# A change to a kernel

A Trainium2 kernel in Tile for eight cores. Each change is traced through the code before it is run; then its result is given, and at the end why.

## The inputs

From the reference program:

~~~python
kernel_name = 'mk_decoder_preln_d1_seqx_r4_0d1588'
~~~

The reference program's inputs, by name, type and shape, before any split over the cores:

~~~text
x: bfloat16 [4, 512, 256]
ctx_1024: bfloat16 [4, 512, 256]
fside_Bx1xSxS2_0: bfloat16 [4, 1, 512, 512]
L0_attn_Wq: bfloat16 [256, 256]
L0_attn_Wk: bfloat16 [256, 256]
L0_attn_Wv: bfloat16 [256, 256]
L0_attn_q_gamma: bfloat16 [16]
L0_attn_q_beta: bfloat16 [16]
L0_attn_k_gamma: bfloat16 [16]
L0_attn_k_beta: bfloat16 [16]
L0_attn_Wo: bfloat16 [256, 256]
L0_attn_bo: bfloat16 [256]
L0_xattn_Wq: bfloat16 [1024, 256]
L0_xattn_Wk: bfloat16 [1024, 256]
L0_xattn_Wv: bfloat16 [1024, 256]
L0_xattn_Wo: bfloat16 [256, 1024]
L0_ffn_gate_w: bfloat16 [256, 8]
L0_ffn_gate_up_w: bfloat16 [8, 256, 1024]
L0_ffn_down_w: bfloat16 [8, 512, 256]
~~~

## The kernel

This version passes the check below. Lines that stand in the diff are not repeated here, as marked.

~~~python
import math
import numpy as np
import ml_dtypes
import concourse.bass as bass
import concourse.tile as tile
from concourse import mybir
from concourse.kernels.custom_comms.mesh import tile_mesh_allgather_device
F32 = mybir.dt.float32
BF = mybir.dt.bfloat16
U32 = mybir.dt.uint32
ALU = mybir.AluOpType
ACTF = mybir.ActivationFunctionType
AX = mybir.AxisListType
S, D, H, HD = 512, 256, 16, 16
EPS = 1e-5
SLOT_TILES = [[0, 3, 1, 2], [1, 2, 0, 3]]
def input_shard_spec():
    b = ("core_a", "core_b")
    return {
        "x": (b, None, None),
        "ctx_1024": (b, None, None),
        "fside_Bx1xSxS2_0": (b, None, None, None),
    }
def _host_tables():
    pos = np.arange(S, dtype=np.float32)[:, None]
    di = np.arange(0, HD, 2, dtype=np.float32) / HD
    theta = pos * np.exp(-di * math.log(10000.0)).astype(np.float32)
    cos = np.repeat(np.cos(theta), 2, axis=1)
# ... lines 29 to 391 stand in the diff
~~~

## The check

Each version is built for the chip and then run in the instruction-level simulator with its race detector on. The run must end, and the outputs must be finite and agree with the reference within bounds. A version can fail by a data race, a semaphore race, a deadlock, NaN or inf, wrong values, a read of memory that it has not written, or a refusal by the build. The simulator fills memory that was never written with NaN and refuses most reads of bytes that still belong to an earlier tile. Tile gives a tile its slot at its first write; tiles of one tag take their slots in the order in which the code first writes them, while other ready work may be reordered; a deadlock over slots is found when the kernel is built.

## Change 1, to the kernel above

~~~diff
--- before.py
+++ after.py
@@ -29,363 +29,369 @@
     sin = np.repeat(np.sin(theta), 2, axis=1)
     sgn = np.concatenate([-np.ones(8), np.ones(8)]).astype(np.float32)[None, :]
     cs = np.stack([cos, sin * sgn], axis=1)
-    rope = np.zeros((2, 128, 4, 2, HD), np.float32)
+    t = np.zeros((2, 128, 4 * 2 * HD + 2), np.float32)
     for h in range(2):
-        for s, t in enumerate(SLOT_TILES[h]):
-            rope[h, :, s] = cs[t * 128:(t + 1) * 128]
-    sel = np.zeros((2, 128, 2), np.float32)
-    sel[0, :, 1] = 1.0
-    sel[1, :, 0] = 1.0
-    return rope.reshape(2 * 128, -1), sel.reshape(2 * 128, 2)
+        t[h, :, :128] = np.stack([cs[k * 128:(k + 1) * 128] for k in SLOT_TILES[h]], axis=1).reshape(128, 128)
+    t[1, :, 128] = 1.0
+    t[0, :, 129] = 1.0
+    return t.reshape(256, -1)
 def kernel(tc, ins, outs):
     nc = tc.nc
     V, A, G, T, SY = nc.vector, nc.scalar, nc.gpsimd, nc.tensor, nc.sync
     x_d = ins["x"][0]
     ctx_d = ins["ctx_1024"][0]
     mask_d = ins["fside_Bx1xSxS2_0"][0, 0]
-    rope_np, sel_np = _host_tables()
-    rope_c = nc.inline_tensor(rope_np, name="rope_c")
-    sel_c = nc.inline_tensor(sel_np, name="sel_c")
-    ident_c = nc.inline_tensor(np.eye(128).astype(ml_dtypes.bfloat16), name="ident_c")
-    tri_c = nc.inline_tensor(np.triu(np.ones((128, 128))).astype(ml_dtypes.bfloat16), name="tri_c")
+    bf = ml_dtypes.bfloat16
+    tab_c = nc.inline_tensor(_host_tables(), name="tab_c")
+    chead = np.eye(128) - np.kron(np.eye(8), np.full((16, 16), 1 / 16.0))
+    cst_c = nc.inline_tensor(np.concatenate([np.eye(128), chead, np.triu(np.ones((128, 128)))], 1).astype(bf), name="cst_c")
     iota_c = nc.inline_tensor(np.tile(np.arange(8, dtype=np.float32), (128, 1)), name="iota_c")
+    A.preload_act_table_set("natural_log_exp_and_others")
     h = SY.partition_id() % 2
     offs = [h * 128, (3 - h) * 128, (1 - h) * 128, (2 + h) * 128]
     ha = A.partition_id() % 2
     offa = [ha * 128, (3 - ha) * 128, (1 - ha) * 128, (2 + ha) * 128]
-    with tc.sbuf_pool(name="const", bufs=1) as cp, tc.sbuf_pool(name="work", bufs=2) as wp:
-        epst = cp.tile([128, 1], F32, name="epst")
-        G.memset(epst[:], EPS)
-        A.preload_act_table_set("natural_log_exp_and_others")
+    with tc.sbuf_pool(name="const", bufs=1) as cp, tc.sbuf_pool(name="work", bufs=2) as wp, \
+            tc.psum_pool(name="ps", bufs=2) as pp:
+        def ps_s():
+            return pp.tile([128, 2, 512], F32, name="s")
         xs = cp.tile([128, 4, D], BF, name="xs")
-        for s in range(4):
-            A.dma_start(out=xs[:, s, :], in_=x_d[bass.ds(offa[s], 128), :])
-        ident = cp.tile([128, 128], BF, name="ident")
-        G.dma_start(out=ident[:], in_=ident_c[:, :])
-        rope = cp.tile([128, 4, 2, HD], F32, name="rope")
-        A.dma_start(out=rope[:].rearrange("p a b c -> p (a b c)"), in_=rope_c[bass.ds(ha * 128, 128), :])
-        sel = cp.tile([128, 2], F32, name="sel")
-        A.dma_start(out=sel[:], in_=sel_c[bass.ds(ha * 128, 128), :])
+        cst = cp.tile([128, 3, 128], BF, name="cst")
+        wn = [cp.tile([128, 2, D], BF, name="wn%d" % i) for i in range(3)]
+        tab = cp.tile([128, 130], F32, name="tab")
         gb = cp.tile([128, 4, HD], BF, name="gb")
-        for i, n in enumerate(["L0_attn_q_gamma", "L0_attn_q_beta", "L0_attn_k_gamma", "L0_attn_k_beta"]):
+        bo = cp.tile([128, D], BF, name="bo")
+        iota = cp.tile([128, 8], F32, name="iota")
+        gw = cp.tile([128, 2, 8], BF, name="gw")
+        SY.dma_start(out=xs[:, 0, :], in_=x_d[bass.ds(offs[0], 128), :])
+        A.dma_start(out=xs[:, 2, :], in_=x_d[bass.ds(offa[2], 128), :])
+        G.dma_start(out=cst[:].rearrange("p a b -> p (a b)"), in_=cst_c[:, :])
+        def load_w(eng, i, n):
+            eng.dma_start(out=wn[i][:], in_=ins[n][:, :].rearrange("(t p) d -> p t d", p=128))
+        load_w(SY, 0, "L0_attn_Wk")
+        load_w(A, 2, "L0_attn_Wq")
+        load_w(G, 1, "L0_attn_Wv")
+        SY.dma_start(out=xs[:, 1, :], in_=x_d[bass.ds(offs[1], 128), :])
+        A.dma_start(out=xs[:, 3, :], in_=x_d[bass.ds(offa[3], 128), :])
+        A.dma_start(out=tab[:], in_=tab_c[bass.ds(ha * 128, 128), :])
+        for i, n in enumerate(["L0_attn_k_gamma", "L0_attn_k_beta", "L0_attn_q_gamma", "L0_attn_q_beta"]):
             G.dma_start(out=gb[:, i, :], in_=ins[n][:].unsqueeze(0).to_broadcast([128, HD]))
-        bo = cp.tile([128, D], BF, name="bo")
         G.dma_start(out=bo[:], in_=ins["L0_attn_bo"][:].unsqueeze(0).to_broadcast([128, D]))
-        tri = cp.tile([128, 128], BF, name="tri")
-        G.dma_start(out=tri[:], in_=tri_c[:, :])
-        iota = cp.tile([128, 8], F32, name="iota")
         G.dma_start(out=iota[:], in_=iota_c[:, :])
+        G.dma_start(out=gw[:], in_=ins["L0_ffn_gate_w"][:, :].rearrange("(k p) e -> p k e", p=128))
         def load_t(name, ap, rows, cols):
             t = cp.tile([128, cols // 128, rows], BF, name=name)
             SY.dma_start_transpose(out=t[:], in_=ap)
             return t
-        wqT = load_t("wqT", ins["L0_attn_Wq"][:, :], D, D)
-        wkT = load_t("wkT", ins["L0_attn_Wk"][:, :], D, D)
-        wvT = load_t("wvT", ins["L0_attn_Wv"][:, :], D, D)
         ctxT = load_t("ctxT", ctx_d, S, D)
         xwkT = load_t("xwkT", ins["L0_xattn_Wk"][:, :], 1024, D)
         xwvT = load_t("xwvT", ins["L0_xattn_Wv"][:, :], 1024, D)
-        woT = load_t("woT", ins["L0_attn_Wo"][:, :], D, D)
         mT = cp.tile([128, 4, 256], BF, name="mT")
         for s in range(2):
             SY.dma_start_transpose(out=mT[:, :, s * 128:(s + 1) * 128], in_=mask_d[bass.ds(offs[s], 128), :])
+        woT = load_t("woT", ins["L0_attn_Wo"][:, :], D, D)
         xwqT = load_t("xwqT", ins["L0_xattn_Wq"][:, :], 1024, D)
         xwoT = load_t("xwoT", ins["L0_xattn_Wo"][:, :], D, 1024)
-        gw = cp.tile([128, 2, 8], BF, name="gw")
-        SY.dma_start(out=gw[:], in_=ins["L0_ffn_gate_w"][:, :].rearrange("(k p) e -> p k e", p=128))
         wgu = cp.tile([128, 8, 2, 1024], BF, name="wgu")
         wdn = cp.tile([128, 8, 4, D], BF, name="wdn")
         for e in range(8):
             SY.dma_start(out=wgu[:, e], in_=ins["L0_ffn_gate_up_w"][e].rearrange("(k p) f -> p k f", p=128))
             SY.dma_start(out=wdn[:, e], in_=ins["L0_ffn_down_w"][e].rearrange("(k p) d -> p k d", p=128))
-        for w in (wqT, wkT):
-            mw = wp.tile([128, 2, H], F32, name="mw")
-            wv = w[:].rearrange("p k (h i) -> p k h i", i=HD)
-            V.tensor_reduce(out=mw[:], in_=wv, axis=AX.X, op=ALU.add)
-            V.tensor_scalar(out=mw[:], in0=mw[:], scalar1=1.0 / HD, scalar2=None, op0=ALU.mult)
-            V.tensor_tensor(out=wv, in0=wv, in1=mw[:].unsqueeze(3).to_broadcast([128, 2, H, HD]), op=ALU.subtract)
-        T1 = cp.tile([128, 2, 4, HD], BF, name="T1")
-        T2 = cp.tile([128, 2, 4, HD], BF, name="T2")
-        T3 = cp.tile([128, 2, 4, HD], F32, name="T3")
-        T3p = cp.tile([128, 2, 4, 4, 32], BF, name="T3p")
-        T3T = cp.tile([128, 2, 4, 128], BF, name="T3T")
+        ident, tri = cst[:, 0], cst[:, 2]
+        sel = tab[:, 128:130]
+        wT = cp.tile([128, 2, 768], BF, name="wT")
+        for kd in range(2):
+            ps = ps_s()
+            for i in range(3):
+                for ot in range(2):
+                    c = i * 256 + ot * 128
+                    T.matmul(ps[:, c // 512, c % 512:c % 512 + 128], wn[i][:, ot, kd * 128:(kd + 1) * 128], cst[:, 0 if i == 1 else 1], start=True, stop=True)
+            A.copy(out=wT[:, kd, :], in_=ps[:].rearrange("p a b -> p (a b)")[:, 0:768])
+        rope = tab[:, 0:128].rearrange("p (s c i) -> p s c i", s=4, c=2)
+        T1 = cp.tile([128, 4, 2, HD], BF, name="T1")
+        T2 = cp.tile([128, 4, 2, HD], BF, name="T2")
+        T3 = cp.tile([128, 4, 2, HD], F32, name="T3")
+        T3b = cp.tile([128, 4, 2, HD], F32, name="T3b")
+        T3p = cp.tile([128, 6, 4, 32], BF, name="T3p")
+        T3T = cp.tile([128, 6, 128], BF, name="T3T")
         G.memset(T3p[:], 0.0)
         cosv, sinv = rope[:, :, 0, :], rope[:, :, 1, :]
-        tmp = cp.tile([128, 4, HD], F32, name="ttmp")
-        def perm(ap3):
-            return ap3
         for i in range(2):
             gam, bet = gb[:, 2 * i, :], gb[:, 2 * i + 1, :]
-            gb4 = gam.unsqueeze(1).to_broadcast([128, 4, HD])
-            bb4 = bet.unsqueeze(1).to_broadcast([128, 4, HD])
-            G.tensor_tensor(out=T1[:, i], in0=cosv, in1=gb4, op=ALU.mult)
+            b4 = [128, 4, HD]
+            G.tensor_tensor(out=T1[:, :, i], in0=cosv, in1=gam.unsqueeze(1).to_broadcast(b4), op=ALU.mult)
             for half in range(2):
                 lo = slice(8 * half, 8 * half + 8)
                 gp = gam.rearrange("p (a two) -> p a two", two=2)[:, :, 1 - half].unsqueeze(1).to_broadcast([128, 4, 8])
                 bp = bet.rearrange("p (a two) -> p a two", two=2)[:, :, 1 - half].unsqueeze(1).to_broadcast([128, 4, 8])
-                G.tensor_tensor(out=T2[:, i, :, lo], in0=sinv[:, :, lo], in1=gp, op=ALU.mult)
-                G.tensor_tensor(out=tmp[:, :, lo], in0=sinv[:, :, lo], in1=bp, op=ALU.mult)
-            G.tensor_tensor(out=T3[:, i], in0=cosv, in1=bb4, op=ALU.mult)
-            G.tensor_tensor(out=T3[:, i], in0=T3[:, i], in1=tmp[:], op=ALU.add)
-            for j in range(4):
-                G.tensor_copy(out=T3p[:, i, :, j, 0:HD], in_=T3[:, i])
-        xnT = cp.tile([128, 2, S], BF, name="xnT")
-        kT = cp.tile([128, 4, 5, 128], BF, name="kT")
-        qT = cp.tile([128, 4, 3, 128], BF, name="qT")
-        vaug = cp.tile([128, 6, H, HD + 1], BF, name="vaug")
-        qkp = cp.tile([128, 6, H, 32], BF, name="qkp")
-        G.memset(qkp[:], 0.0)
-        G.memset(vaug[:, :, :, HD:HD + 1], 1.0)
-        em = cp.tile([128, 4, 256], BF, name="em")
+                G.tensor_tensor(out=T2[:, :, i, lo], in0=sinv[:, :, lo], in1=gp, op=ALU.mult)
+                G.tensor_tensor(out=T3b[:, :, i, lo], in0=sinv[:, :, lo], in1=bp, op=ALU.mult)
+            G.tensor_tensor(out=T3[:, :, i], in0=cosv, in1=bet.unsqueeze(1).to_broadcast(b4), op=ALU.mult)
+        G.tensor_tensor(out=T3[:], in0=T3[:], in1=T3b[:], op=ALU.add)
+        G.tensor_copy(out=T3p[:, 0:4, :, 0:HD], in_=T3[:, :, 0].unsqueeze(2).to_broadcast([128, 4, 4, HD]))
+        for dup in range(2):
+            G.tensor_copy(out=T3p[:, 4:6, :, dup * HD:(dup + 1) * HD], in_=T3[:, 0:2, 1].unsqueeze(2).to_broadcast([128, 2, 4, HD]))
+        pt = pp.tile([128, 8, 128], BF, name="t")
+        for u in range(6):
+            T.transpose(pt[:, u, :], T3p[:, u].rearrange("p j i -> p (j i)"), ident)
+        A.copy(out=T3T[:], in_=pt[:, 0:6])
+        kT = cp.tile([128, 4, 4, 128], BF, name="kT")
+        qT = cp.tile([128, 4, 2, 128], BF, name="qT")
+        vaug = cp.tile([128, 5, H, HD + 1], BF, name="vaug")
+        G.memset(vaug[:, 0:3, :, HD:HD + 1], 1.0)
+        G.tensor_copy(out=vaug[:, 3, :, HD], in_=sel[:, 1:2].to_broadcast([128, H]))
+        G.tensor_copy(out=vaug[:, 4, :, HD], in_=sel[:, 0:1].to_broadcast([128, H]))
+        xb = cp.tile([128, 2, D], F32, name="xb")
+        def stats(src):
+            st = wp.tile([128, 6], F32, name="st")
+            mv = wp.tile([128, 2], F32, name="mv")
+            rs = wp.tile([128, 2], F32, name="rs")
+            V.bn_stats(out=st[:], in_=src)
+            V.bn_aggr(out=mv[:], in_=st[:])
+            G.tensor_scalar(out=rs[:, 0:1], in0=mv[:, 1:2], scalar1=EPS, scalar2=-0.5, op0=ALU.add, op1=ALU.pow)
+            return mv, rs
+        def transpose_evac(dst, src):
+            pt = pp.tile([128, 2, 128], BF, name="t")
+            for k in range(2):
+                T.transpose(pt[:, k, :], src[:, k * 128:(k + 1) * 128], ident)
+            V.tensor_copy(out=dst, in_=pt[:])
+        def phase_a(s):
+            mv, rs = stats(xs[:, s, :])
+            G.tensor_scalar(out=rs[:, 1:2], in0=mv[:, 1:2], scalar1=EPS, scalar2=EPS, op0=ALU.add, op1=ALU.mult)
+            xc = wp.tile([128, D], BF, name="xc")
+            V.tensor_scalar(out=xc[:], in0=xs[:, s, :], scalar1=mv[:, 0:1], scalar2=None, op0=ALU.subtract)
+            xcT = wp.tile([128, 2, 128], BF, name="xcT")
+            transpose_evac(xcT[:], xc)
+            ps = ps_s()
+            for k in range(2):
+                T.matmul(ps[:, 0, :], xcT[:, k, :], wT[:, k, 0:512], start=(k == 0), stop=(k == 1))
+            n = 2 if s < 2 else 1
+            if n == 2:
+                for k in range(2):
+                    T.matmul(ps[:, 1, 0:256], xcT[:, k, :], wT[:, k, 512:768], start=(k == 0), stop=(k == 1))
+            qk = ps[:, 0:n, 0:256].rearrange("p n (h i) -> p n h i", i=HD)
+            sq = wp.tile([128, n, H, HD], BF, name="sq")
+            A.activation(out=sq[:], in_=qk, func=ACTF.Square)
+            ss = wp.tile([128, n, H], F32, name="ss")
+            V.tensor_reduce(out=ss[:], in_=sq[:], axis=AX.X, op=ALU.add)
+            A.activation(out=ss[:], in_=ss[:], func=ACTF.Ln, scale=1.0 / HD, bias=rs[:, 1:2])
+            A.activation(out=ss[:], in_=ss[:], func=ACTF.Exp, scale=-0.5)
+            vv = ps[:, 0, 256:512].rearrange("p (h i) -> p h i", i=HD)
+            if s >= 2:
+                rm = wp.tile([128, 1], F32, name="rm")
+                G.tensor_tensor(out=rm[:], in0=rs[:, 0:1], in1=sel[:, s - 2:s - 1], op=ALU.mult)
+                A.activation(out=vaug[:, 4 if s == 2 else 3, :, 0:HD], in_=vv, func=ACTF.Copy, scale=rm[:, 0:1])
+            if s < 3:
+                A.activation(out=vaug[:, s, :, 0:HD], in_=vv, func=ACTF.Copy, scale=rs[:, 0:1])
+            qn = wp.tile([128, n, H, HD], BF, name="qn")
+            V.tensor_tensor(out=qn[:], in0=qk, in1=ss[:].unsqueeze(3).to_broadcast([128, n, H, HD]), op=ALU.mult)
+            kp = wp.tile([128, H, 32], BF, name="kp")
+            qp = wp.tile([128, 2, H, HD], BF, name="qp")
+            for i in range(n):
+                d1 = kp[:, :, 0:HD] if i == 0 else qp[:, 0]
+                V.tensor_tensor(out=d1, in0=qn[:, i], in1=T1[:, s, i].unsqueeze(1).to_broadcast([128, H, HD]), op=ALU.mult)
+                for half in range(2):
+                    lo = slice(8 * half, 8 * half + 8)
+                    d2 = kp[:, :, HD + 8 * half:HD + 8 * half + 8] if i == 0 else qp[:, 1, :, lo]
+                    V.tensor_tensor(
+                        out=d2,
+                        in0=qn[:, i].rearrange("p h (a two) -> p h a two", two=2)[:, :, :, 1 - half],
+                        in1=T2[:, s, i, lo].unsqueeze(1).to_broadcast([128, H, 8]), op=ALU.mult)
+            ptk = pp.tile([128, 4, 128], BF, name="t")
+            for g in range(4):
+                T.transpose(ptk[:, g, :], kp[:, 4 * g:4 * g + 4, :].rearrange("p j i -> p (j i)"), ident)
+            V.tensor_tensor(out=kT[:, :, s, :], in0=ptk[:], in1=T3T[:, s].unsqueeze(1).to_broadcast([128, 4, 128]), op=ALU.add)
+            if n == 2:
+                qq = wp.tile([128, H, 2, HD], BF, name="qq")
+                for dup in range(2):
+                    V.tensor_tensor(out=qq[:, :, dup, :], in0=qp[:, 0], in1=qp[:, 1], op=ALU.add)
+                ptq = pp.tile([128, 4, 128], BF, name="t")
+                for g in range(4):
+                    T.transpose(ptq[:, g, :], qq[:, 4 * g:4 * g + 4].rearrange("p j c i -> p (j c i)"), ident)
+                V.tensor_tensor(out=qT[:, :, s, :], in0=ptq[:], in1=T3T[:, 4 + s].unsqueeze(1).to_broadcast([128, 4, 128]), op=ALU.add)
+                G.tensor_tensor(out=xb[:, s], in0=xs[:, s, :], in1=bo[:], op=ALU.add)
+        rz1 = cp.tile([128, 2, H], F32, name="rz1")
+        rzx = cp.tile([128, 2, H], F32, name="rzx")
+        BLOCKS = [[(0, 0, True), (2, 4, False)], [(0, 0, False), (1, 1, True), (2, 2, False), (3, 3, False)]]
+        def self_attn(qs):
+            blocks = BLOCKS[qs]
+            nb = len(blocks)
+            ng = 4 // nb
+            po = pp.tile([128, H, HD + 1], F32, name="o")
+            first = True
+            for gp in range(4 // ng):
+                for jp in range(2):
+                    ps = ps_s()
+                    pv = ps[:].rearrange("p j (g b q) -> p j g b q", g=ng, b=nb)
+                    pb = wp.tile([128, 2, ng, nb, 128], BF, name="pb%d" % qs, bufs=3)
+                    for gg in range(ng):
+                        for b, (ks, vs, diag) in enumerate(blocks):
+                            for jj in range(2):
+                                r = 32 * (2 * jp + jj)
+                                g = gp * ng + gg
+                                T.matmul(pv[:, jj, gg, b, :], kT[r:r + 32, g, ks, :], qT[r:r + 32, g, qs, :], start=True, stop=True, tile_position=(r, 0))
+                    A.activation(out=pb[:].rearrange("p j g b q -> p (j g b q)"), in_=ps[:].rearrange("p a b -> p (a b)"), func=ACTF.Exp, scale=0.25)
+                    for b, (ks, vs, diag) in enumerate(blocks):
+                        if diag:
+                            w = pb[:, :, :, b, :].rearrange("p j g q -> p (j g) q") if ng > 1 else pb[:, :, 0, b, :]
+                            V.tensor_tensor(out=w, in0=w, in1=tri.unsqueeze(1).to_broadcast([128, 2 * ng, 128]), op=ALU.mult)
+                    for jj in range(2):
+                        for gg in range(ng):
+                            hh = 4 * (gp * ng + gg) + 2 * jp + jj
+                            for b, (ks, vs, diag) in enumerate(blocks):
+                                T.matmul(po[:, hh, :], pb[:, jj, gg, b, :], vaug[:, vs, hh, :], start=first, stop=(b == nb - 1), skip_group_check=True)
+                                first = False
+            return po
+        x1 = cp.tile([128, 2, D], F32, name="x1")
+        qxT = cp.tile([128, 2, 8, 128], BF, name="qxT")
+        def ln_T(src):
+            mv, rs = stats(src)
+            xn = wp.tile([128, D], BF, name="xn")
+            V.tensor_scalar(out=xn[:], in0=src, scalar1=mv[:, 0:1], scalar2=rs[:, 0:1], op0=ALU.subtract, op1=ALU.mult)
+            return xn
+        def phase_c(s, po):
+            V.reciprocal(out=rz1[:, s], in_=po[:, :, HD])
+            on = wp.tile([128, H, HD], BF, name="on")
+            V.tensor_tensor(out=on[:], in0=po[:, :, 0:HD], in1=rz1[:, s].unsqueeze(2).to_broadcast([128, H, HD]), op=ALU.mult)
+            onT = wp.tile([128, 2, 128], BF, name="onT")
+            transpose_evac(onT[:], on[:].rearrange("p h i -> p (h i)"))
+            py = pp.tile([128, D], F32, name="t")
+            for k in range(2):
+                T.matmul(py[:], onT[:, k, :], woT[:, k, :], start=(k == 0), stop=(k == 1))
+            V.tensor_tensor(out=x1[:, s], in0=py[:], in1=xb[:, s], op=ALU.add)
+            xn = ln_T(x1[:, s])
+            xnT = wp.tile([128, 2, 128], BF, name="xnT")
+            transpose_evac(xnT[:], xn)
+            ps = ps_s()
+            pv = ps[:].rearrange("p a (b q) -> p (a b) q", q=128)
+            for et in range(8):
+                for k in range(2):
+                    T.matmul(pv[:, et, :], xwqT[:, k, et * 128:(et + 1) * 128], xnT[:, k, :], start=(k == 0), stop=(k == 1))
+            A.copy(out=qxT[:, s, 0:4], in_=pv[:, 0:4])
+            V.tensor_copy(out=qxT[:, s, 4:8], in_=pv[:, 4:8])
+        em = cp.tile([128, 2, 4, 128], BF, name="em")
         kxT = cp.tile([128, 8, S], BF, name="kxT")
         vx = cp.tile([128, 4, H, 65], BF, name="vx")
         G.memset(vx[:, :, :, 64:65], 1.0)
-        def layernorm(dst, src, tagp):
-            st = wp.tile([128, 6], F32, name="st")
-            mv = wp.tile([128, 2], F32, name="mv")
-            V.bn_stats(out=st[:], in_=src)
-            V.bn_aggr(out=mv[:], in_=st[:])
-            A.activation(out=mv[:, 1:2], in_=mv[:, 1:2], func=ACTF.Ln, bias=epst[:, 0:1])
-            A.activation(out=mv[:, 1:2], in_=mv[:, 1:2], func=ACTF.Exp, scale=-0.5)
-            V.tensor_scalar(out=dst, in0=src, scalar1=mv[:, 0:1], scalar2=mv[:, 1:2], op0=ALU.subtract, op1=ALU.mult)
-        with tc.psum_pool(name="psA", bufs=2) as pp:
+        def cross_kv():
+            for ep in range(4):
+                ps = ps_s()
+                for e2 in range(2):
+                    et = 2 * ep + e2
+                    for k in range(2):
+                        T.matmul(ps[:, e2, :], xwkT[:, k, et * 128:(et + 1) * 128], ctxT[:, k, :], start=(k == 0), stop=(k == 1))
+                A.copy(out=kxT[:, 2 * ep:2 * ep + 2, :], in_=ps[:])
+            for kt in range(4):
+                ps = ps_s()
+                for hf in range(2):
+                    for k in range(2):
+                        T.matmul(ps[:, hf, :], ctxT[:, k, kt * 128:(kt + 1) * 128], xwvT[:, k, hf * 512:(hf + 1) * 512], start=(k == 0), stop=(k == 1))
+                (V.tensor_copy if kt % 2 else A.copy)(out=vx[:, kt, :, 0:64], in_=ps[:].rearrange("p a (h i) -> p (a h) i", i=64))
+            for s in range(2):
+                A.activation(out=em[:, s], in_=mT[:, :, s * 128:(s + 1) * 128], func=ACTF.Exp)
+        x2 = cp.tile([128, 2, D], F32, name="x2")
+        last_exp = [None]
+        def cross_attn(s):
+            oT = wp.tile([128, 8, 128], BF, name="oT")
+            for hq in range(4):
+                po = pp.tile([128, 4, 65], F32, name="o")
+                first = True
+                for h2 in range(2):
+                    hp = 2 * hq + h2
+                    ps = ps_s()
+                    pv = ps[:].rearrange("p j (k q) -> p j k q", q=128)
+                    pb = wp.tile([128, 2, 4, 128], BF, name="pbx", bufs=3)
+                    for kt in range(4):
+                        for jj in range(2):
+                            r = 64 * jj
+                            T.matmul(pv[:, jj, kt, :], kxT[r:r + 64, hp, kt * 128:(kt + 1) * 128], qxT[r:r + 64, s, hp, :], start=True, stop=True, tile_position=(r, 0))
+                    last_exp[0] = A.activation(out=pb[:].rearrange("p j k q -> p (j k q)"), in_=ps[:].rearrange("p a b -> p (a b)"), func=ACTF.Exp)
+                    eng = G if hp % 4 == 1 else V
+                    eng.tensor_tensor(out=pb[:], in0=pb[:], in1=em[:, s].unsqueeze(1).to_broadcast([128, 2, 4, 128]), op=ALU.mult)
+                    for jj in range(2):
+                        for kt in range(4):
+                            T.matmul(po[:, 2 * h2 + jj, :], pb[:, jj, kt, :], vx[:, kt, 2 * hp + jj, :], start=first, stop=(kt == 3), skip_group_check=True)
+                            first = False
+                rz = rzx[:, s, 4 * hq:4 * hq + 4]
+                V.reciprocal(out=rz, in_=po[:, :, 64])
+                on = wp.tile([128, 4, 64], BF, name="onx")
+                V.tensor_tensor(out=on[:], in0=po[:, :, 0:64], in1=rz.unsqueeze(2).to_broadcast([128, 4, 64]), op=ALU.mult)
+                transpose_evac(oT[:, 2 * hq:2 * hq + 2, :], on[:].rearrange("p j i -> p (j i)"))
+            py = pp.tile([128, D], F32, name="t")
+            for et in range(8):
+                T.matmul(py[:], oT[:, et, :], xwoT[:, et, :], start=(et == 0), stop=(et == 7))
+            V.tensor_tensor(out=x2[:, s], in0=py[:], in1=x1[:, s], op=ALU.add)
+        gate = cp.tile([128, 2, 8], F32, name="gate")
+        xnT3 = cp.tile([128, 2, 2, 128], BF, name="xnT3")
+        yb = [cp.tile([128, D], BF, name="yb%d" % s) for s in range(2)]
+        def phase_e(s):
+            xn = ln_T(x2[:, s])
+            transpose_evac(xnT3[:, s], xn)
+        def router(s):
+            pl = pp.tile([128, 8], F32, name="t")
+            for k in range(2):
+                T.matmul(pl[:], xnT3[:, s, k, :], gw[:, k, :], start=(k == 0), stop=(k == 1))
+            lg = wp.tile([128, 8], F32, name="lg")
+            V.tensor_copy(out=lg[:], in_=pl[:])
+            mx = wp.tile([128, 8], F32, name="mx")
+            ix = wp.tile([128, 8], U32, name="ix")
+            V.max(out=mx[:], in_=lg[:])
+            V.max_index(out=ix[:], in_max=mx[:], in_values=lg[:])
+            ixf = wp.tile([128, 2], F32, name="ixf")
+            V.tensor_copy(out=ixf[:], in_=ix[:, 0:2])
+            w12 = wp.tile([128, 2], F32, name="w12")
+            ee = wp.tile([128, 1], F32, name="ee")
+            V.tensor_tensor(out=ee[:], in0=mx[:, 1:2], in1=mx[:, 0:1], op=ALU.subtract)
+            A.activation(out=ee[:], in_=ee[:], func=ACTF.Tanh, scale=0.5)
+            V.tensor_scalar(out=w12[:, 0:1], in0=ee[:], scalar1=-0.5, scalar2=0.5, op0=ALU.mult, op1=ALU.add)
+            V.tensor_scalar(out=w12[:, 1:2], in0=ee[:], scalar1=0.5, scalar2=0.5, op0=ALU.mult, op1=ALU.add)
+            ga = wp.tile([128, 2, 8], F32, name="ga")
             for i in range(2):
-                ns = 2 if i == 0 else 4
-                pt = pp.tile([128, 4, 128], BF, name="ptr")
-                for s in range(ns):
-                    T.transpose(pt[:, s, :], T3p[:, i, s].rearrange("p j i -> p (j i)"), ident[:])
-                A.copy(out=T3T[:, i, 0:ns], in_=pt[:, 0:ns])
-            for s in range(4):
-                xn = wp.tile([128, D], BF, name="xn")
-                layernorm(xn[:], xs[:, s, :], "a")
-                pt = pp.tile([128, 4, 128], BF, name="ptr")
-                for k in range(2):
-                    T.transpose(pt[:, k, :], xn[:, k * 128:(k + 1) * 128], ident[:])
-                V.tensor_copy(out=xnT[:, :, s * 128:(s + 1) * 128], in_=pt[:, 0:2, :])
-            def proj_norm(ps, slot, i, dst):
-                sq = wp.tile([128, H, HD], BF, name="sq")
-                A.activation(out=sq[:], in_=ps, func=ACTF.Square)
-                ss = wp.tile([128, H], F32, name="ss")
-                V.tensor_reduce(out=ss[:], in_=sq[:], axis=AX.X, op=ALU.add)
-                A.activation(out=ss[:], in_=ss[:], func=ACTF.Ln, scale=1.0 / HD, bias=epst[:, 0:1])
-                A.activation(out=ss[:], in_=ss[:], func=ACTF.Exp, scale=-0.5)
-                qn = wp.tile([128, H, HD], BF, name="qn")
-                V.tensor_tensor(out=qn[:], in0=ps, in1=ss[:].unsqueeze(2).to_broadcast([128, H, HD]), op=ALU.mult)
-                t1 = wp.tile([128, H, HD], BF, name="t1")
-                t2 = wp.tile([128, H, HD], BF, name="t2")
-                V.tensor_tensor(out=t1[:], in0=qn[:], in1=T1[:, i, slot].unsqueeze(1).to_broadcast([128, H, HD]), op=ALU.mult)
-                for half in range(2):
-                    lo = slice(8 * half, 8 * half + 8)
-                    V.tensor_tensor(
-                        out=t2[:, :, lo],
-                        in0=qn[:].rearrange("p h (a two) -> p h a two", two=2)[:, :, :, 1 - half],
-                        in1=T2[:, i, slot, lo].unsqueeze(1).to_broadcast([128, H, 8]),
-                        op=ALU.mult,
-                    )
-                V.tensor_tensor(out=dst[:, :, 0:HD], in0=t1[:], in1=t2[:], op=ALU.add)
-            for s in range(4):
-                sl = slice(s * 128, (s + 1) * 128)
-                pkv = pp.tile([128, 512], F32, name="pkv")
-                for k in range(2):
-                    T.matmul(pkv[:, 0:256], xnT[:, k, sl], wkT[:, k, :], start=(k == 0), stop=(k == 1))
-                for k in range(2):
-                    T.matmul(pkv[:, 256:512], xnT[:, k, sl], wvT[:, k, :], start=(k == 0), stop=(k == 1))
-                A.copy(out=vaug[:, s, :, 0:HD], in_=pkv[:, 256:512].rearrange("p (h i) -> p h i", i=HD))
-                proj_norm(pkv[:, 0:256].rearrange("p (h i) -> p h i", i=HD), s, 1, qkp[:, 2 + s])
-                if s < 2:
-                    pq = pp.tile([128, 256], F32, name="pq")
-                    for k in range(2):
-                        T.matmul(pq[:], xnT[:, k, sl], wqT[:, k, :], start=(k == 0), stop=(k == 1))
-                    proj_norm(pq[:].rearrange("p (h i) -> p h i", i=HD), s, 0, qkp[:, s])
-            G.tensor_scalar(out=vaug[:, 4], in0=vaug[:, 2], scalar1=sel[:, 0:1], scalar2=None, op0=ALU.mult)
-            G.tensor_scalar(out=vaug[:, 5], in0=vaug[:, 3], scalar1=sel[:, 1:2], scalar2=None, op0=ALU.mult)
-            for u in range(6):
-                pt = pp.tile([128, 4, 128], BF, name="ptr")
-                for g in range(4):
-                    T.transpose(pt[:, g, :], qkp[:, u, 4 * g:4 * g + 4, :].rearrange("p j i -> p (j i)"), ident[:])
-                i, s = (0, u) if u < 2 else (1, u - 2)
-                dst = qT[:, :, s, :] if u < 2 else kT[:, :, s, :]
-                V.tensor_tensor(out=dst, in0=pt[:], in1=T3T[:, i, s].unsqueeze(1).to_broadcast([128, 4, 128]), op=ALU.add)
-            for (dst, a, b) in ((qT[:, :, 2, :], qT[:, :, 0, :], qT[:, :, 1, :]), (kT[:, :, 4, :], kT[:, :, 2, :], kT[:, :, 3, :])):
-                tb = wp.tile([128, 4, 128], BF, name="tb")
-                V.tensor_scalar(out=tb[:], in0=a, scalar1=sel[:, 0:1], scalar2=None, op0=ALU.mult)
-                V.scalar_tensor_tensor(out=dst, in0=b, scalar=sel[:, 1:2], in1=tb[:], op0=ALU.mult, op1=ALU.add)
-            A.activation(out=em[:], in_=mT[:], func=ACTF.Exp)
-            for et in range(8):
-                pk = pp.tile([128, 512], F32, name="pkv")
-                for k in range(2):
-                    T.matmul(pk[:], xwkT[:, k, et * 128:(et + 1) * 128], ctxT[:, k, :], start=(k == 0), stop=(k == 1))
-                A.copy(out=kxT[:, et, :], in_=pk[:])
-            for kt in range(4):
-                for hf in range(2):
-                    pv = pp.tile([128, 512], F32, name="pkv")
-                    for k in range(2):
-                        T.matmul(pv[:], ctxT[:, k, kt * 128:(kt + 1) * 128], xwvT[:, k, hf * 512:(hf + 1) * 512], start=(k == 0), stop=(k == 1))
-                    A.copy(out=vx[:, kt, hf * 8:(hf + 1) * 8, 0:64], in_=pv[:].rearrange("p (h i) -> p h i", i=64))
-        x1 = cp.tile([128, 2, D], F32, name="x1")
-        xb = cp.tile([128, 2, D], F32, name="xb")
-        for s in range(2):
-            G.tensor_tensor(out=xb[:, s], in0=xs[:, s, :], in1=bo[:], op=ALU.add)
-        zs = cp.tile([128, 2, H], F32, name="zs")
-        zx = cp.tile([128, 8, 2, 2], F32, name="zx")
-        onT = cp.tile([128, 2, 256], BF, name="onT")
-        BLK = [(0, 0), (1, 1), (1, 0), (1, 2)]
-        with tc.psum_pool(name="psS", bufs=2) as pS, tc.psum_pool(name="psO", bufs=1) as pO:
-            po = [pO.tile([128, H, HD + 1], F32, name="po%d" % s) for s in range(2)]
-            first = [True, True]
-            def pv(qs, hh, lhsT, vslot, last=False):
-                T.matmul(po[qs][:, hh, :], lhsT, vaug[:, vslot, hh, :], start=first[qs], stop=last, skip_group_check=True)
-                first[qs] = False
-            for g in range(5):
-                for jp in range(2):
-                    ps = pS.tile([128, 2, 4, 128], F32, name="ps")
-                    pb = wp.tile([128, 2, 4, 128], BF, name="pb", bufs=3)
-                    for n in range(4):
-                        for jj in range(2):
-                            j = 2 * jp + jj
-                            r = slice(32 * j, 32 * j + 32)
-                            if g == 0:
-                                T.matmul(ps[:, jj, n, :], kT[r, n, 4, :], qT[r, n, 2, :], start=True, stop=True, tile_position=(32 * j, 0))
-                            else:
-                                qs, ks = BLK[n]
-                                T.matmul(ps[:, jj, n, :], kT[r, g - 1, ks, :], qT[r, g - 1, qs, :], start=True, stop=True, tile_position=(32 * j, 0))
-                    A.activation(out=pb[:], in_=ps[:], func=ACTF.Exp, scale=0.25)
-                    if g > 0:
-                        V.tensor_tensor(out=pb[:, :, 0:2, :], in0=pb[:, :, 0:2, :],
-                                        in1=tri[:].unsqueeze(1).unsqueeze(1).to_broadcast([128, 2, 2, 128]), op=ALU.mult)
-                    for jj in range(2):
-                        j = 2 * jp + jj
-                        for n in range(4):
-                            if g == 0:
-                                hh = 4 * n + j
-                                pv(0, hh, pb[:, jj, n, :], 4)
-                                pv(1, hh, pb[:, jj, n, :], 5)
-                            else:
-                                hh = 4 * (g - 1) + j
-                                qs, ks = BLK[n]
-                                pv(qs, hh, pb[:, jj, n, :], ks, last=(g == 4))
-            for s in range(2):
-                V.tensor_copy(out=zs[:, s], in_=po[s][:, :, HD])
-                rz = wp.tile([128, H], F32, name="rz")
-                V.reciprocal(out=rz[:], in_=zs[:, s])
-                on = wp.tile([128, H, HD], BF, name="on")
-                V.tensor_tensor(out=on[:], in0=po[s][:, :, 0:HD], in1=rz[:].unsqueeze(2).to_broadcast([128, H, HD]), op=ALU.mult)
-                pt = pO.tile([128, 2, 128], BF, name="ptb")
-                for k in range(2):
-                    T.transpose(pt[:, k, :], on[:].rearrange("p h i -> p (h i)")[:, k * 128:(k + 1) * 128], ident[:])
-                V.tensor_copy(out=onT[:, :, s * 128:(s + 1) * 128], in_=pt[:])
-                py = pO.tile([128, 256], F32, name="py")
-                for k in range(2):
-                    T.matmul(py[:], onT[:, k, s * 128:(s + 1) * 128], woT[:, k, :], start=(k == 0), stop=(k == 1))
-                V.tensor_tensor(out=x1[:, s], in0=py[:], in1=xb[:, s], op=ALU.add)
-        xnT2 = cp.tile([128, 2, 256], BF, name="xnT2")
-        qxT = cp.tile([128, 8, 256], BF, name="qxT")
-        oT = cp.tile([128, 8, 256], BF, name="oT")
-        x2 = cp.tile([128, 2, D], F32, name="x2")
-        def ln_T(dstT, src, pool):
-            for s in range(2):
-                xn = wp.tile([128, D], BF, name="xn")
-                layernorm(xn[:], src[:, s, :], "b")
-                pt = pool.tile([128, 2, 128], BF, name="ptc")
-                for k in range(2):
-                    T.transpose(pt[:, k, :], xn[:, k * 128:(k + 1) * 128], ident[:])
-                V.tensor_copy(out=dstT[:, :, s * 128:(s + 1) * 128], in_=pt[:])
-        with tc.psum_pool(name="psD", bufs=2) as pD:
-            ln_T(xnT2, x1, pD)
-            for et in range(8):
-                pq = pD.tile([128, 256], F32, name="pq2")
-                for k in range(2):
-                    T.matmul(pq[:], xwqT[:, k, et * 128:(et + 1) * 128], xnT2[:, k, :], start=(k == 0), stop=(k == 1))
-                (A.copy if et % 2 else V.tensor_copy)(out=qxT[:, et, :], in_=pq[:])
-        with tc.psum_pool(name="psX", bufs=2) as pX, tc.psum_pool(name="psX1", bufs=1) as pX1:
-            for pr in range(8):
-                pbs = []
-                for kp in range(2):
-                    ps = pX.tile([128, 2, 2, 256], F32, name="px")
-                    pb = wp.tile([128, 2, 2, 256], BF, name="pbx", bufs=4)
-                    for kk in range(2):
-                        for jj in range(2):
-                            r = slice(64 * jj, 64 * jj + 64)
-                            kt = 2 * kp + kk
-                            T.matmul(ps[:, jj, kk, :], kxT[r, pr, kt * 128:(kt + 1) * 128], qxT[r, pr, :], start=True, stop=True, tile_position=(64 * jj, 0))
-                    A.activation(out=pb[:], in_=ps[:], func=ACTF.Exp)
-                    V.tensor_tensor(out=pb[:], in0=pb[:], in1=em[:, 2 * kp:2 * kp + 2, :].unsqueeze(1).to_broadcast([128, 2, 2, 256]), op=ALU.mult)
-                    pbs.append(pb)
-                po = pX.tile([128, 2, 2, 65], F32, name="pox")
-                fst = True
-                for kt in range(4):
-                    for s in range(2):
-                        for jj in range(2):
-                            T.matmul(po[:, s, jj, :], pbs[kt // 2][:, jj, kt % 2, s * 128:(s + 1) * 128], vx[:, kt, 2 * pr + jj, :],
-                                     start=fst, stop=(kt == 3), skip_group_check=True)
-                            fst = False
-                V.tensor_copy(out=zx[:, pr], in_=po[:, :, :, 64])
-                rz = wp.tile([128, 2, 2], F32, name="rzx")
-                V.reciprocal(out=rz[:], in_=zx[:, pr])
-                on = wp.tile([128, 2, 2, 64], BF, name="onx")
-                V.tensor_tensor(out=on[:], in0=po[:, :, :, 0:64], in1=rz[:].unsqueeze(3).to_broadcast([128, 2, 2, 64]), op=ALU.mult)
-                pt = pX1.tile([128, 2, 128], BF, name="ptx")
-                for s in range(2):
-                    T.transpose(pt[:, s, :], on[:, s].rearrange("p j i -> p (j i)"), ident[:])
-                V.tensor_copy(out=oT[:, pr, :], in_=pt[:].rearrange("p s q -> p (s q)"))
-            for s in range(2):
-                py = pX1.tile([128, 256], F32, name="pyx")
-                for et in range(8):
-                    T.matmul(py[:], oT[:, et, s * 128:(s + 1) * 128], xwoT[:, et, :], start=(et == 0), stop=(et == 7))
-                V.tensor_tensor(out=x2[:, s], in0=py[:], in1=x1[:, s], op=ALU.add)
-        xnT3 = cp.tile([128, 2, 256], BF, name="xnT3")
-        gate = cp.tile([128, 2, 8], F32, name="gate")
-        yb = cp.tile([128, 2, D], BF, name="yb")
-        with tc.psum_pool(name="psM", bufs=2) as pM, tc.psum_pool(name="psM1", bufs=1) as pM1:
-            ln_T(xnT3, x2, pM1)
-            for s in range(2):
-                pl = pM1.tile([128, 8], F32, name="ptc")
-                for k in range(2):
-                    T.matmul(pl[:], xnT3[:, k, s * 128:(s + 1) * 128], gw[:, k, :], start=(k == 0), stop=(k == 1))
-                lg = wp.tile([128, 8], F32, name="lg")
-                V.tensor_copy(out=lg[:], in_=pl[:])
-                mx = wp.tile([128, 8], F32, name="mx")
-                ix = wp.tile([128, 8], U32, name="ix")
-                V.max(out=mx[:], in_=lg[:])
-                V.max_index(out=ix[:], in_max=mx[:], in_values=lg[:])
-                ixf = wp.tile([128, 2], F32, name="ixf")
-                V.tensor_copy(out=ixf[:], in_=ix[:, 0:2])
-                w12 = wp.tile([128, 2], F32, name="w12")
-                ee = wp.tile([128, 1], F32, name="ee")
-                V.tensor_tensor(out=ee[:], in0=mx[:, 1:2], in1=mx[:, 0:1], op=ALU.subtract)
-                A.activation(out=ee[:], in_=ee[:], func=ACTF.Tanh, scale=0.5)
-                V.tensor_scalar(out=w12[:, 0:1], in0=ee[:], scalar1=-0.5, scalar2=0.5, op0=ALU.mult, op1=ALU.add)
-                V.tensor_scalar(out=w12[:, 1:2], in0=ee[:], scalar1=0.5, scalar2=0.5, op0=ALU.mult, op1=ALU.add)
-                ga = wp.tile([128, 2, 8], F32, name="ga")
-                for i in range(2):
-                    V.tensor_scalar(out=ga[:, i], in0=iota[:], scalar1=ixf[:, i:i + 1], scalar2=w12[:, i:i + 1], op0=ALU.is_equal, op1=ALU.mult)
-                V.tensor_tensor(out=gate[:, s], in0=ga[:, 0], in1=ga[:, 1], op=ALU.add)
-            A.preload_act_table_set("silu_and_others")
+                V.tensor_scalar(out=ga[:, i], in0=iota[:], scalar1=ixf[:, i:i + 1], scalar2=w12[:, i:i + 1], op0=ALU.is_equal, op1=ALU.mult)
+            V.tensor_tensor(out=gate[:, s], in0=ga[:, 0], in1=ga[:, 1], op=ALU.add)
+        def experts(s):
             for e in range(8):
-                hT = wp.tile([128, 4, 256], BF, name="hT")
-                for fp in range(2):
-                    pg = pM.tile([128, 2, 256], F32, name="pg")
-                    pu = pM.tile([128, 2, 256], F32, name="pu")
-                    for (dst, base) in ((pg, 0), (pu, 512)):
-                        for f2 in range(2):
-                            c0 = base + (2 * fp + f2) * 128
-                            for k in range(2):
-                                T.matmul(dst[:, f2, :], wgu[:, e, k, c0:c0 + 128], xnT3[:, k, :], start=(k == 0), stop=(k == 1))
-                    sg = wp.tile([128, 2, 256], BF, name="sg")
-                    A.activation(out=sg[:], in_=pg[:], func=ACTF.Silu)
-                    V.tensor_tensor(out=hT[:, 2 * fp:2 * fp + 2, :], in0=sg[:], in1=pu[:], op=ALU.mult)
-                pd = pM.tile([128, 2, 256], F32, name="pd")
-                for s in range(2):
+                ps = ps_s()
+                pv = ps[:].rearrange("p u (f q) -> p u f q", q=128)
+                for u in range(2):
                     for f in range(4):
-                        T.matmul(pd[:, s, :], hT[:, f, s * 128:(s + 1) * 128], wdn[:, e, f, :], start=(f == 0), stop=(f == 3))
-                for s in range(2):
-                    dst = yb[:, s] if e == 7 else x2[:, s]
-                    V.scalar_tensor_tensor(out=dst, in0=pd[:, s, :], scalar=gate[:, s, e:e + 1], in1=x2[:, s], op0=ALU.mult, op1=ALU.add)
-        every = cp.tile([128, 8, 2 * D], BF, name="every")
-        tile_mesh_allgather_device(tc, every[:], yb[:].rearrange("p s d -> p (s d)"), "R p f -> S p R f", replica_groups=[list(range(8))])
-        o = outs[0]
-        for r in range(8):
-            for s in range(2):
+                        c0 = u * 512 + f * 128
+                        for k in range(2):
+                            T.matmul(pv[:, u, f, :], wgu[:, e, k, c0:c0 + 128], xnT3[:, s, k, :], start=(k == 0), stop=(k == 1))
+                sg = wp.tile([128, 512], BF, name="sg")
+                A.activation(out=sg[:], in_=ps[:, 0, :], func=ACTF.Silu)
+                hT = wp.tile([128, 4, 128], BF, name="hT")
+                V.tensor_tensor(out=hT[:].rearrange("p f q -> p (f q)"), in0=sg[:], in1=ps[:, 1, :], op=ALU.mult)
+                pd = pp.tile([128, D], F32, name="o")
+                for f in range(4):
+                    T.matmul(pd[:], hT[:, f, :], wdn[:, e, f, :], start=(f == 0), stop=(f == 3))
+                dst = yb[s][:] if e == 7 else x2[:, s]
+                V.scalar_tensor_tensor(out=dst, in0=pd[:], scalar=gate[:, s, e:e + 1], in1=x2[:, s], op0=ALU.mult, op1=ALU.add)
+        def gather(s):
+            every = cp.tile([128, 8, D], BF, name="every%d" % s)
+            tile_mesh_allgather_device(tc, every[:], yb[s][:], "R p f -> S p R f", replica_groups=[list(range(8))])
+            for r in range(8):
                 t = SLOT_TILES[r % 2][s]
-                eng = SY if s else A
-                eng.dma_start(out=o[r // 2, t * 128:(t + 1) * 128, :], in_=every[:, r, s * D:(s + 1) * D])
+                eng = SY if r % 2 else A
+                eng.dma_start(out=outs[0][r // 2, t * 128:(t + 1) * 128, :], in_=every[:, r, :])
+        for s in (0, 2, 1, 3):
+            phase_a(s)
+        po_a = self_attn(0)
+        phase_c(0, po_a)
+        cross_kv()
+        po_b = self_attn(1)
+        phase_c(1, po_b)
+        cross_attn(0)
+        phase_e(0)
+        cross_attn(1)
+        phase_e(1)
+        with tc.issue_after(last_exp[0].ins):
+            pre = A.preload_act_table_set("silu_and_others")
+        with tc.issue_after(pre.ins):
+            router(0)
+            experts(0)
+            router(1)
+            experts(1)
+        with tc.issue_after(pre.ins):
+            gather(0)
+            gather(1)
~~~

### Trace

1. The hunks, in order.
 - Host tables: `rope` and `sel` merge into one [256, 130] table. `cst_c` holds identity, a head-centring matrix and the triangle.
 - Loads: q, k and v weights arrive untransposed in `wn`. `xs`, `gw` and the constants change queues. A new `wT` is built on TensorE.
 - Rope tiles: T1/T2/T3 are indexed [slot, k/q], and T3p/T3T have six entries.
 - One PSUM pool, tags `s`, `t`, `o`, bufs 2, replaces all the earlier pools.
 - `phase_a` folds LayerNorm into the projections; GpSimd computes `pow`; k stays an unsummed pair and q is duplicated.
 - Self and cross attention run per query slot; `em`, `qxT`, `xnT3` get a slot axis.
 - Router, experts and gather run per slot under `issue_after`; two all-gathers replace one.

2. PSUM space. `s` is 2·512·4 = 4096 B, two banks, times 2 slots = 4. `t` is at most 8·128·2 = 2048 B, one bank, times 2 = 2. `o` is at most 16·17·4 = 1088 B, one bank, times 2 = 2. The total is exactly 8. In SBUF the large tiles are `wgu` 32 KiB and `wdn` 16 KiB, with the others at about 8 KiB or less, so the sum is far under the roughly 208 KiB usable.

3. Table. `cs` is (512, 2, 16); stacking four 128-row pieces on axis 1 gives (128, 4, 2, 16) = 128 columns, matching `s=4, c=2`. Column 128 is 1 for h=1 and column 129 is 1 for h=0, the old `sel`. SY DMAs use `offs`, A DMAs use `offa`, each from its own engine's id.

4. `wT`. `T.matmul(ps[...], wn[i][:, ot, kd*128:...], cst[:, 0 if i == 1 else 1])` gives out[m, n] = Σp W[ot·128+p, kd·128+m]·C[p, n], the transposed block, centred per 16-column head for k and q. For i=0, ot=0, c=0; for i=1, ot=1, c=384, still bank 0; for i=2, c=512 and 640, bank 1 columns 0 and 128. Columns 0 to 767 are written, and the copy reads `0:768`. Each block is a complete single matmul, so later `start` clears lose nothing; the Trainium skill's PSUM page says `first_mm` clears bits and not data.

5. Rope terms. `gb` now loads k gamma/beta first, so i=0 is k and i=1 is q, as `T1[:, s, i]` uses them. T3b is written for both i and both halves before the add. T3p entries 0–3 carry the k term in 0:16 with zeros above from the memset; entries 4–5 carry the q term in both halves. kp holds t1 in 0:16 and t2 in 16:32; qq holds the sum twice. The 32-row product is then (t1+T3)·q + t2·q = k·q. Closed.

6. Does dropping the LayerNorm scale from q and k change values? proj·r/√(mean(proj²)·r²+eps) equals proj/√(mean(proj²)+eps/r²), and 1/r² = var+EPS. `rs[:, 1:2]` is (var+EPS)·EPS and enters as `bias` of Ln at scale 1/16. V is scaled by `rs[:, 0:1]`. Values hold. GpSimd reads only `mv` and `sel` in SBUF, legal memory; the Trainium skill does not say whether GpSimd takes `pow`, so a small doubt stays.

7. First reads in `phase_a`. s=0: n=2, ps bank 0 has 512 columns and bank 1 has 0:256, both written before `qk` reads them. s=2: n=1, only bank 0 is read. `kp` is fully written: 0:16, 16:24, 24:32. `vaug` is [128, 5, ...]: s=2 writes slots 4 and 2, s=3 writes slot 3 only, s=0 and 1 write their own. Column 16 comes from the memset for 0:3 and from `sel` for 3 and 4. Every row has a writer.

8. Causality. For h=0, tiles are [0,3,1,2]: query tile 0 sees itself plus slot 2 with V and ones times sel0 = 0; query tile 3 sees all, with sel1 = 1. For h=1, [1,2,0,3]: tile 1 sees tile 0 through slot 4 with sel0 = 1; tile 2 sees tiles 2, 1, 0, and slot 3 is zeroed by sel1 = 0. Correct.

9. Accumulation and row tiles in `self_attn`. qs=0: nb=2, ng=2; head = 4·(gp·2+gg)+2jp+jj covers 0..15. qs=1: ng=1, gp 0..3, also 0..15. `start=first` is true once, clearing the bank; each later head first overwrites, then adds. Could two row tiles share a bank? Row r=32·(2jp+jj) writes `pv[:, jj]`, and jj selects the 512-word bank, so concurrent row tiles land in different banks. The next jp takes another tile instance and waits for slot release. The mask view merges (j g) with j stride ng·nb·128 = ng times the g stride, a legal merge.

10. `phase_c` and cross attention. `pv[:, et]` groups of two finish before the next `start` in that bank. qxT halves 0:4 and 4:8 are banks 0 and 1. Cross row tiles r=0 and 64 again use bank jj. `em[:, s]` is [128, 4, 128] of `mT` columns of that slot. For hq=3, heads 12..15 go to `oT[:, 6:8]`, matching `xwoT` blocks of two 64-wide heads. The copy into `vx` reads `ps` with its 2×8 heads merged at stride 64. `po` with four heads of 65 has one start and adds per kt. All match.

11. Slot deadlock? `o`: po_a is drained by `phase_c(0, po_a)` before po_b is first written; cross and expert tiles drain in place. `t`: at most one transpose tile is open before its evacuation. `s`: each is evacuated in the same trip. `mv`/`rs` live within one slot's phase and have two slots. No reader of a tile is traced after two newer first writes of its tag that would block it.

12. `issue_after`. `pre` follows the last exp of `cross_attn(1)`; the edges are on ScalarE only. The last exp needs nothing from router or experts, and `phase_e` uses no ScalarE. No cycle. Tanh now follows the silu preload; the Trainium skill says a back-end pass normally puts a load before every activation that needs one.

13. Experts. c0 for u=1, f=3 is 896, ending at 1024. Gate is bank 0, up is bank 1. `x2[:, s]` is read as `in1` until e=7 writes `yb[s]`. xnT3 was made from x2 earlier, ordered by Tile.

14. Gather. `every0` and `every1` are separate tiles, and yb tiles are separate. Output rows are [r//2, tile of slot s], each written once over s and r. The inside of `tile_mesh_allgather_device` is not printed, so two calls in one kernel stay unjudged.

15. Weighing: no printed line yields a fault. The riskiest new access is the shared two-slot PSUM pool with once-started accumulators, closed by `start=first` with one bank per `po` and `pv[:, jj, ...]` per row tile. Residual doubts are `pow` on GpSimd, `pre.ins` and the doubled all-gather. The forecast is a pass.

Verdict before the run: it passes the check (chance of passing: 79 in 100).

### Result

The version was refused by the build.

~~~text
AssertionError: tensor_scalar on nc.gpsimd: op0=add and op1=pow must each be one of bypass, add, subtract, mult, max, min, is_equal, is_gt, is_ge, is_le, is_lt, the Pool engine's TENSOR_SCALAR op set (neuron-cc: NCC_IXCG966 "Instruction engine check failed (Pool)"; a bit-vector op pair is a Vector-engine-only form there, NCC_IBIR766). not_equal and the bit-vector ops run on nc.vector.tensor_scalar; divide, pow, mod and abs_max on neither engine's tensor_scalar
~~~

## Trying a fix

The message refuses a `tensor_scalar` on `nc.gpsimd` with op0=add and op1=pow. Only the first line of that shape in `stats` has this pair: `G.tensor_scalar(out=rs[:, 0:1], ..., op0=ALU.add, op1=ALU.pow)`, which the change added in place of the old Ln and Exp of `layernorm`. Step 6 left `pow` as a doubt. The message also excludes `pow` from VectorE's `tensor_scalar`, so moving the line there cures nothing. The add and mult pair in `phase_a` is allowed, and no other printed line uses `pow`. The repair must supply (var+EPS)^-0.5 in `rs[:, 0:1]`. ScalarE's Ln with a bias tile of EPS, then Exp at scale -0.5, gives it from the table set already preloaded. `phase_e` then uses ScalarE, so `last_exp` must name its Exp, or `pre` could go ahead of it.

~~~diff
--- before.py
+++ after.py
@@ -60,4 +60,7 @@
         wn = [cp.tile([128, 2, D], BF, name="wn%d" % i) for i in range(3)]
         tab = cp.tile([128, 130], F32, name="tab")
+        epst = cp.tile([128, 1], F32, name="epst")
+        G.memset(epst[:], EPS)
+        last_exp = [None]
         gb = cp.tile([128, 4, HD], BF, name="gb")
         bo = cp.tile([128, D], BF, name="bo")
@@ -149,5 +152,6 @@
             V.bn_stats(out=st[:], in_=src)
             V.bn_aggr(out=mv[:], in_=st[:])
-            G.tensor_scalar(out=rs[:, 0:1], in0=mv[:, 1:2], scalar1=EPS, scalar2=-0.5, op0=ALU.add, op1=ALU.pow)
+            A.activation(out=rs[:, 0:1], in_=mv[:, 1:2], func=ACTF.Ln, bias=epst[:, 0:1])
+            last_exp[0] = A.activation(out=rs[:, 0:1], in_=rs[:, 0:1], func=ACTF.Exp, scale=-0.5)
             return mv, rs
         def transpose_evac(dst, src):
@@ -291,5 +295,4 @@
                 A.activation(out=em[:, s], in_=mT[:, :, s * 128:(s + 1) * 128], func=ACTF.Exp)
         x2 = cp.tile([128, 2, D], F32, name="x2")
-        last_exp = [None]
         def cross_attn(s):
             oT = wp.tile([128, 8, 128], BF, name="oT")
~~~

No refused operation remains on `G`, and the Ln and Exp pair is the form that the passing kernel used. `epst` adds 4 bytes of data per partition. The Exp of `phase_e(1)` depends on `cross_attn(1)` through `x2`, and nothing it needs comes from `router`, so `issue_after` closes no cycle. The doubts are faults that the refusal hid: the two all-gathers, `pre.ins`, and Copy with a scale operand per partition. A pass is likelier than not. Chance of passing: 72 in 100.

The patched version passed the check.

The run confirms that the build accepts `stats` with Ln and Exp and that the doubts the forecast listed do not fail the check; the patched version was not run on a chip. The patch cures the fault and gives up part of the change: this power returns from GpSimd to ScalarE, and `pre` now waits for the Exp of `phase_e(1)`. No run tested moving `last_exp` alone, so its "must" is unproven.

## Why change 1 failed

Both ops of a Pool `tensor_scalar` have to come from a fixed set, and `pow` is outside it. The rule comes from the build's message. Before the change `layernorm` formed this quantity with ScalarE activations, and the two Pool `tensor_scalar` calls, on `vaug`, used `ALU.mult`. The refusal falls on the instruction itself; no shape, slot or semaphore plays a part.

On a chip. The build refuses this version, so no program exists and nothing reaches a chip.

The trace in hindsight. Step 6 met the deciding operand and left it open with "so a small doubt stays". It tested memory access and the algebra, but not whether the op is legal for that instruction and engine. Its remark that GpSimd "reads only `mv` and `sel`" is also too narrow: in `phase_a` GpSimd reads `rs[:, 0:1]` for `rm`, and `xs` and `bo` for `xb`. All of these are in SBUF, so the finding about memory stands. Step 15 then wrote that "no printed line yields a fault" while still listing that doubt. The removed lines gave a warning: `pow` appears nowhere in them, so it was a new operand with no precedent.

Step 12 speaks of the silu preload followed by Tanh without settling the load; the pass of the patched version shows that the check accepts it. The pass also shows that `pre.ins` and the doubled all-gather, the other doubts of step 15, do not fail the check. Step 1 says that the constants change queues, which is false: `cst` is loaded from `G`, as `ident` and `tri` were, `tab` from `A`, as `rope` and `sel` were, and `iota` stays on `G`. This has no part in the refusal.

To carry over. When a change moves arithmetic to GpSimd, check each ALU op against what that engine's particular instruction accepts: the message admits no `pow` in `tensor_scalar` on Pool or Vector, while ScalarE's Ln and Exp form the same power.
